# Opening loads spread over seven landing slots and two issuing queues, with the slot tables extended over the operand ring

A Trainium2 kernel in raw Bass, reviewed for correctness before it was run.

## The reference

~~~python
import numpy as np
import jax
import jax.numpy as jnp
def _softmax(x, axis=-1):
    return jax.nn.softmax(x, axis=axis)
def _gelu(x):
    return jax.nn.gelu(x, approximate=True)
def _silu(x):
    return jax.nn.silu(x)
def _sigmoid(x):
    return jax.nn.sigmoid(x)
def _layernorm(x, axis=-1, eps=1e-05):
    m = jnp.mean(x, axis=axis, keepdims=True)
    v = jnp.var(x, axis=axis, keepdims=True)
    return (x - m) / jnp.sqrt(v + eps)
def _scatter_add(tgt, idx, src, axis=0):
    return tgt.at[idx].add(src)
def _segment_sum(src, seg, n):
    return jax.ops.segment_sum(src, seg, n)
kernel_name = 'mk_cond_resid_d2_seqx_r4_52c477'
def setup_inputs(seed: int=0):
    np.random.seed(seed)
    _w = jnp.asarray
    def _rec_inputs():
        import jax
        import jax.numpy as jnp
        _rk = jax.random.key(seed)
        x = -0.000125 + 0.9999 * jax.random.normal(jax.random.fold_in(_rk, 1), (8, 256, 1024), jnp.float32)
        _lenS = 256 - jax.random.randint(jax.random.fold_in(_rk, 7), (8,), 0, max(1, 256 // 4) + 1, jnp.int32)
        _lenS2 = 256 - jax.random.randint(jax.random.fold_in(_rk, 8), (8,), 0, max(1, 256 // 4) + 1, jnp.int32)
        itok_B_0_7 = jax.random.randint(jax.random.fold_in(_rk, 11), (8,), 0, 8, jnp.int32)
        itok_B_0_15 = jax.random.randint(jax.random.fold_in(_rk, 12), (8,), 0, 16, jnp.int32)
        return (x, itok_B_0_7, itok_B_0_15)
    x, itok_B_0_7, itok_B_0_15 = _rec_inputs()
    def _L0_cond_setup():
        import jax, jax.numpy as jnp
        import numpy as np
        TOP_K = 2
        LANG_BIAS = 5.0
        SCALING = 32.0 / 16.0
        LANGUAGE_PAD_ID = -1
        key = jax.random.key(seed)
        ks = jax.random.split(key, 6)
        B, T, D, O, E, R = (4, 512, 1024, 1024, 8, 16)
        x = jax.random.normal(ks[0], (B, T, D), dtype=jnp.float32)
        language_ids = jax.random.randint(ks[1], (B,), 0, E).astype(jnp.int64)
        W = jax.random.normal(ks[2], (O, D), dtype=jnp.float32) * (1.0 / np.sqrt(D))
        Wr = jax.random.normal(ks[3], (E, D), dtype=jnp.float32) * (1.0 / np.sqrt(D))
        A = jax.random.normal(ks[4], (E, R, D), dtype=jnp.float32) * (1.0 / np.sqrt(D))
        Bm = jax.random.normal(ks[5], (O, R), dtype=jnp.float32) * 0.0
        Bm = jnp.broadcast_to(Bm, (E, O, R)) + jax.random.normal(ks[5], (E, O, R), dtype=jnp.float32) * 0.02
        return {'x': x, 'language_ids': language_ids, 'W': W, 'Wr': Wr, 'A': A, 'B': Bm}
    _L0_cond_all = _L0_cond_setup()
    _L0_cond_in = {k: v for k, v in _L0_cond_all.items() if k in ('W', 'Wr', 'A', 'B')}
    del _L0_cond_all
    def _L1_cond_setup():
        import jax, jax.numpy as jnp
        import numpy as np
        MAX_LORAS = 16
        IN, OUT = (1024, 1024)
        B, S = (8, 512)
        key = jax.random.key(seed)
        k1, k2, k3 = jax.random.split(key, 3)
        x = jax.random.normal(k1, (B, S, IN), dtype=jnp.float32)
        adapter_ids = jax.random.randint(k2, (B,), 0, MAX_LORAS)
        weight = jax.random.normal(k3, (MAX_LORAS, OUT, IN), dtype=jnp.float32) * 0.02
        return {'x': x, 'adapter_ids': adapter_ids, 'weight': weight}
    _L1_cond_all = _L1_cond_setup()
    _L1_cond_in = {k: v for k, v in _L1_cond_all.items() if k in ('weight',)}
    del _L1_cond_all
    return {'x': x, 'itok_B_0_7': itok_B_0_7, 'itok_B_0_15': itok_B_0_15, 'L0_cond_W': _L0_cond_in['W'], 'L0_cond_Wr': _L0_cond_in['Wr'], 'L0_cond_A': _L0_cond_in['A'], 'L0_cond_B': _L0_cond_in['B'], 'L1_cond_weight': _L1_cond_in['weight']}
def reference(x, itok_B_0_7, itok_B_0_15, L0_cond_W, L0_cond_Wr, L0_cond_A, L0_cond_B, L1_cond_weight):
    import jax
    import jax.numpy as jnp
    def _L0_cond_ref(x, language_ids, W, Wr, A, B):
        import jax, jax.numpy as jnp
        import numpy as np
        TOP_K = 2
        LANG_BIAS = 5.0
        SCALING = 32.0 / 16.0
        LANGUAGE_PAD_ID = -1
        base = jnp.einsum('btd,od->bto', x, W)
        E = Wr.shape[0]
        logits = jnp.einsum('btd,ed->bte', x.astype(jnp.float32), Wr.astype(jnp.float32))
        expert_targets = language_ids
        valid = expert_targets >= 0
        tgt = jnp.where(valid, expert_targets, 0)
        bias = jax.nn.one_hot(tgt, E, dtype=logits.dtype) * LANG_BIAS
        bias = jnp.where(valid[:, None], bias, 0.0)
        logits = logits + bias[:, None, :]
        topw, topi = jax.lax.top_k(logits, TOP_K)
        weights = jax.nn.softmax(topw, axis=-1)
        gates = jnp.sum(jax.nn.one_hot(topi, E, dtype=weights.dtype) * weights[..., None], axis=-2)
        gates = gates.astype(x.dtype)
        h = jnp.einsum('btd,erd->bter', x, A)
        lora_out = jnp.einsum('bter,bte,eor->bto', h, gates, B)
        return base + SCALING * lora_out
    def _L1_cond_ref(x, adapter_ids, weight):
        import jax, jax.numpy as jnp
        import numpy as np
        MAX_LORAS = 16
        IN, OUT = (1024, 1024)
        B, S = (8, 512)
        w = weight[adapter_ids]
        return jnp.einsum('bsi,boi->bso', x, w)
    x = x + _L0_cond_ref(x, itok_B_0_7, L0_cond_W, L0_cond_Wr, L0_cond_A, L0_cond_B)
    x = x + _L1_cond_ref(x, itok_B_0_15, L1_cond_weight)
    return x
_drawn_inputs = setup_inputs
def setup_inputs(seed=0):
    import zlib
    import numpy as np
    out = dict(_drawn_inputs(seed))
    spreads = {}
    factors = {'L0_cond_Wr': 4.977}
    for name, (base, spread) in spreads.items():
        noise = np.random.default_rng([zlib.crc32(name.encode()), seed]).standard_normal(out[name].shape)
        drawn = base * np.exp(spread * noise) if base else spread * noise
        out[name] = jnp.asarray(drawn.astype(out[name].dtype))
    for name, factor in factors.items():
        out[name] = (out[name] * factor).astype(out[name].dtype)
    return out
~~~

## The kernel before

This version passed the check below.

Parts that the change does not touch are left out, as marked.

~~~python
import concourse.bass as bass
from concourse import mybir
from contextlib import ExitStack
def cond_resid_kernel(nc, x, lang_ids, adapter_ids, w0, wr, a, b, w1, out):
    F32 = mybir.dt.float32
    F32R = mybir.dt.float32r
    I32 = mybir.dt.int32
    U32 = mybir.dt.uint32
    ALU = mybir.AluOpType
    ACT = mybir.ActivationFunctionType
    NB, T, D = x.shape
    E, R, _ = a.shape
    NA = w1.shape[0]
    P = 128
    Q = 4
    S = P // Q
    DQ = D // Q
    M = D // P
    HM = M // 2
    HALF = 512
    XT = HALF // P
    TT = T // P
    SPANS = NB * T // (2 * HALF)
    ER = E * R
    FC = ER + E
    LANG_BIAS = 5.0
    SCALING = 2.0
    GATE_STEPS = 10
    WARM = 44
    FILL = 12
    assert ER == P and M == 8 and T == 2 * P and SPANS == 2 and HALF == HM * P
    ORDER = (1, 2, 6, 7, 5, 4, 3)
    AT = {i: j for j, i in enumerate(ORDER)}
    QUARTERS = ("11", "22", "21", "12")
    ADDED = ("11", "22", "12")
    def product_end(s, i, r=HM - 1):
        first = 16 * (7 * s + AT[i])
        return first + HM * (r + 1) if s == 0 and i in (1, 2) else first + 12 + r + 1
    def k_end(s, i, k):
        return 16 * (7 * s + AT[i]) + HM * (k + 1)
    def x_item(s, h, t):
        return ("x", s, h, t)
    GROUPS = 3
    NW1 = NB * M
    L1_OUTS = NB * 2 * TT
    OUTS = 4
    KEPT = 4
    RAW = 3
    RAW1 = 5
    EARLY = 9
    EARLY_TURNS = 8
    LOADS = ([("a",)] + [x_item(0, 0, t) for t in range(XT)] + [("w", m) for m in range(HM)] +
             [x_item(0, 1, t) for t in range(XT)] + [("w", m) for m in range(HM, M)] + [("b",)] +
             [x_item(1, h, t) for h in range(2) for t in range(XT)])
    N_LOADS = len(LOADS)
    SLOT = {item: k % RAW for k, item in enumerate(LOADS)}
    for n in range(NW1):
        SLOT["w1", n] = (N_LOADS + n) % RAW if n < EARLY else (n - EARLY + RAW) % RAW1
    ALL_LOADS = LOADS + [("w1", n) for n in range(NW1)]
    TURN_AT = {item: k for k, item in enumerate(ALL_LOADS)}
    FILLS, BEFORE = {}, {}
    for s in range(RAW1):
        here = [item for item in ALL_LOADS if SLOT[item] == s]
        for k, item in enumerate(here):
            FILLS[item] = k + 1
            BEFORE[item] = here[k - 1] if k else None
    PIECES = [("xt", t) for t in range(XT)] + [("wt", r) for r in range(HM)]
    PIECES += [("x", 0, 6, t) for t in range(XT)] + [("u", 6, r) for r in range(HM)]
    PIECES += [("u", 7, r) for r in range(HM)] + [("x", 0, 7, k) for k in range(HM)] + [("b",)]
    for i in (5, 4, 3):
        PIECES += [("bd",)] if i == 4 else []
        PIECES += [("u", i, r) for r in range(HM)] + [("x", 0, i, k) for k in range(HM)]
    for i in ORDER:
        PIECES += [("x", 1, i, k) for k in range(HM)]
    PIECE_AT = {p: k for k, p in enumerate(PIECES)}
    RING = 8
    UNITS = []
    for s in range(SPANS):
        for i in ORDER:
            if s == 0 and i in (1, 2):
                continue
            for k in range(HM):
                UNITS += [(s, i, k, low) for low in range(2 if i in (1, 2, 6) else 1)]
    UNIT_AT = {u: n for n, u in enumerate(UNITS)}
    x_rows = x.rearrange("n t d -> (n t) d")
    out_rows = out.rearrange("n t d -> (n t) d")
    a_rows = a.rearrange("e r d -> (e r) d")
    w1_rows = w1.rearrange("n o i -> (n o) i")
    b_pairs = b.rearrange("(c e) (s k) r -> c s e (k r)", c=Q, s=S)
    x1_kept = nc.dram_tensor("x1_kept", [NB, P, M, T], F32, kind="Internal").ap()
    ctx = ExitStack()
    with ctx:
        def sb(name, shape, dt=F32):
            return ctx.enter_context(nc.sbuf_tensor(name, shape, dt))
        def sem(name):
            return ctx.enter_context(nc.semaphore(name))
        OP = HM * HALF
        W_SHAPE, X_SHAPE, RING_SHAPE = [P, 10 * OP], [P, M, D], [P, RING, HALF]
        with nc.sbuf_tensor("weights_f32", W_SHAPE, F32) as weights_f, \
                nc.sbuf_tensor("turned_w_f32", X_SHAPE, F32) as turned_wf, \
                nc.sbuf_tensor("tokens_f32", X_SHAPE, F32) as tokens_f, \
                nc.sbuf_tensor("ring_f32", RING_SHAPE, F32) as ring_f:
            pass
        weights, turned_w = sb("weights", W_SHAPE, F32R), sb("turned_w", X_SHAPE, F32R)
        tokens, ring = sb("tokens", X_SHAPE, F32R), sb("ring", RING_SHAPE, F32R)
        sums13 = sb("sums13", [P, HM, HALF])
        sums2 = sb("sums2", [P, HM, HALF])
        bT_hi, bT_lo = sb("bT_hi", [ER, D], F32R), sb("bT_lo", [ER, D], F32R)
        bd_hi, bd_lo = sb("bd_hi", [ER, HALF], F32R), sb("bd_lo", [ER, HALF], F32R)
        gT_hi, gT_lo = sb("gT_hi", [ER, 2, HALF], F32R), sb("gT_lo", [ER, 2, HALF], F32R)
        fac = sb("fac", [P, M, ER + S])
        raw = sb("raw", [P, RAW, D])
        stage = sb("stage", [P, 2, D])
        ident = sb("ident", [P, P])
        iota_i = sb("iota_i", [P, E], I32)
        iota_f = sb("iota_f", [P, E])
        lang_i = sb("lang_i", [P, NB], I32)
        lang_f = sb("lang_f", [P, NB])
        bias = sb("bias", [P, NB, E])
        adapters = sb("adapters", [1, NB], I32)
        GT = 2 * XT
# ... lines 122 to 130 left out
        banks = ctx.enter_context(nc.psum_tensor("banks", [P, 8, HALF], F32))
        PLACES = ("1h", "1l", "2h", "2l", "6l", "4h", "7h", "5h", "6h", "3h")
# ... lines 133 to 137 left out
        def quarter_w(i, r, of=turned_wf):
            return of[:, r + (HM if i in (4, 5) else 0), (HALF if i in (3, 4) else 0):][:, 0:HALF]
        def u_part(i, r, low):
            if low and i in (7, 5, 4, 3):
# ... lines 142 to 145 left out
        b_turned = weights_f[:, op_at("3h"):op_at("3h") + D]
        bd_sum = weights_f[:, op_at("3h") + D:op_at("3h") + D + HALF]
        def s2_sum(r):
            return sums2[:, r]
# ... lines 150 to 152 left out
        def half_x(h, t, last):
            return tokens_f[:, h * XT + t, last * HALF:(last + 1) * HALF]
        def own_place(i, k, of):
            h, m = {7: (1, k), 5: (0, k), 4: (0, HM + k), 3: (1, HM + k)}[i]
            return quarter_x(h, m, of)
        def unit(s, i, k, low, of=ring):
            return of[:, UNIT_AT[s, i, k, low] % RING].rearrange("p (t f) -> p t f", t=XT)
        def x_part(s, i, k, low):
            if s == 0 and i in (1, 2):
                return (early_lo if low else early_hi)[:, (HM if i == 2 else 0) + k].rearrange("p (t f) -> p t f", t=XT)
            if low and i in (7, 5, 4, 3):
                return own_place(i, k, tokens)
            return unit(s, i, k, low)
        assert [UNIT_AT[0, 6, k, low] for k in range(HM) for low in range(2)] == list(range(RING))
        def t2_by_tile(t, low):
            return ring[:, low::2, t * P:(t + 1) * P]
        def sides(p):
            kind = p[0]
            if kind == "xt":
                t = p[1]
                cut = slice(t * P, (t + 1) * P)
                return (tokens_f[:, t].rearrange("p (m f) -> p m f", m=M), early_hi[:, :, cut], early_lo[:, :, cut])
            if kind == "wt":
                r = p[1]
                pairs = weights[:, 0:4 * OP].rearrange("p (i l r f) -> p i l r f", i=2, l=2, r=HM)
                return (turned_wf[:, r].rearrange("p (i f) -> p i f", i=2), pairs[:, :, 0, r], pairs[:, :, 1, r])
            if kind == "b":
                return b_turned, bT_hi[:], bT_lo[:]
            if kind == "bd":
                return bd_sum, bd_hi[:], bd_lo[:]
            if kind == "u":
                _, i, r = p
                return s2_sum(r) if i == 6 else quarter_w(i, r), u_part(i, r, 0), u_part(i, r, 1)
            _, s, i, k = p
            if (s, i) == (0, 6):
                return t2_early[:, :, k * P:(k + 1) * P], t2_by_tile(k, 0), t2_by_tile(k, 1)
            if i in (1, 2):
                return quarter_x(0, (HM if i == 2 else 0) + k), unit(s, i, k, 0), unit(s, i, k, 1)
            src = unit(s, i, k, 1, ring_f) if i == 6 else own_place(i, k, tokens_f)
            return src, x_part(s, i, k, 0), x_part(s, i, k, 1)
        def main_bank(s, r):
            return banks[:, (4 * s + r) % 8, :]
        def side_bank(s, r):
            return banks[:, (4 * s + 4 + r) % 8, :]
        def feature_bank(s, h, t):
            return (0 if s else 4) + 2 * h + t // 2
        def features_of(s, h):
            at = feature_bank(s, h, 0)
            return banks[:, at:at + 2, 0:2 * FC]
        def gT_ps(s):
            at = 0 if s else 4
            return banks[:, at:at + 2, :]
        def kept_slot(e):
            return stage[:].rearrange("p a (b f) -> p (a b) f", b=2)[:, e % KEPT]
        wr_raw = sums2[:, 0, 0:2 * P]
        spare = stage[:].rearrange("p s f -> p (s f)")
        h_all = spare[:, 0:GT * FC].rearrange("p (j f) -> p j f", j=GT)
        def scratch(k):
            at = GT * FC + k * GT * E
            return spare[:, at:at + GT * E].rearrange("p (j e) -> p j e", j=GT)
        logits, top, hot1, hot2, gates = (scratch(k) for k in range(5))
        raw_loaded = [sem(f"raw_loaded{s}") for s in range(RAW1)]
        wr_loaded = sem("wr_loaded")
        lang_loaded = sem("lang_loaded")
        adapters_loaded = sem("adapters_loaded")
        wr_zeroed = sem("wr_zeroed")
        consts = sem("consts")
        ones_added = sem("ones_added")
        transposed = sem("transposed")
        fac_done = sem("fac_done")
        setup = sem("setup")
        t1_done = sem("t1_done")
        t2_done = sem("t2_done")
        t3_done = sem("t3_done")
        t4_done = sem("t4_done")
        s1_done = sem("s1_done")
        s2_done = sem("s2_done")
        s3_done = sem("s3_done")
        s4_done = sem("s4_done")
        bd_summed = sem("bd_summed")
        hi_done = sem("hi_done")
        lo_done = sem("lo_done")
        steps = sem("steps")
        featured = sem("featured")
        h_copied = sem("h_copied")
        gate_steps = sem("gate_steps")
        drop_ready = sem("drop_ready")
        second_ready = sem("second_ready")
        gated_ready = sem("gated_ready")
        gT_turned = sem("gT_turned")
        gT_hi_done = sem("gT_hi_done")
        gT_done = sem("gT_done")
        lora_done = sem("lora_done")
        p1_copied = sem("p1_copied")
        p1_added = sem("p1_added")
        u2_copied = sem("u2_copied")
        u3_copied = sem("u3_copied")
        summed_up = sem("summed_up")
        c21_copied = sem("c21_copied")
        kept = [sem(f"kept{s}") for s in range(KEPT)]
        x1_hi_done = sem("x1_hi_done")
        x1_ready = sem("x1_ready")
        x1_loaded = [sem(f"x1_loaded{s}") for s in range(2)]
        w1_hi_done = sem("w1_hi_done")
        w1_ready = sem("w1_ready")
        l1_ready = sem("l1_ready")
        l1_copied = sem("l1_copied")
        stored = [sem(f"stored{s}") for s in range(OUTS)]
        def quarter_at(s, quarter, r):
            return 16 * s + HM * QUARTERS.index(quarter) + r
        def added_at(s, quarter, r):
            return 12 * s + HM * ADDED.index(quarter) + r
        def featured_at(s, h, t):
            return GT * s + XT * h + t
        def w1_part(g, low):
            if g % GROUPS == 2:
                return turned_w[:, HM * low:HM * (low + 1)].rearrange("p s (m f) -> p (s m) f", m=2)
            at = 4 * OP * (g % GROUPS) + 2 * OP * low
            return weights[:, at:at + 2 * OP].rearrange("p (m f) -> p m f", m=M)
        def w1_dest(n, low):
            return w1_part(n // HM, low)[:, :, (n % HM) * P:(n % HM + 1) * P]
        W1_TURNS = 4
        TURN_SLOT = [n % 2 if n < EARLY_TURNS else (n - EARLY_TURNS + 2) % W1_TURNS for n in range(NW1)]
        TURN_BEFORE = [max((k for k in range(n) if TURN_SLOT[k] == TURN_SLOT[n]), default=None) for n in range(NW1)]
        def w1_turn(n):
            at = 8 * OP + TURN_SLOT[n] * D
            return weights_f[:, at:at + D]
        def x1_place(row, low, of=tokens):
            at = (row % 2) * XT + (0 if low else 2)
            return of[:, at:at + 2]
        def x1_landed(row):
            if row == 0:
                return x1_place(row, 1, tokens_f)
            if row == 1:
                return turned_wf[:, HM:HM + 2]
            return stage[:] if row % 2 == 0 else sums2[:].rearrange("p (s a) f -> p s (a f)", s=2)
        def x1_part(row, low):
            return x1_place(row, low).rearrange("p s (m f) -> p (s m) f", m=HM)
        def raw_tile(slot):
            return raw[:, slot] if slot < RAW else ring_f[:, 2 * (slot - RAW):2 * (slot - RAW) + 2]\
                .rearrange("p s f -> p (s f)")
        def l1_bank(o):
            return banks[:, (o + 4) % 8, :]
        block = ctx.enter_context(nc.Block())
        @block.sync
        def _(sp):
            def fill(item, rows):
                s = SLOT[item]
                for c in range(Q):
                    sp.dma_start(raw_tile(s)[c * S:(c + 1) * S, :].rearrange("p (q j) -> p q j", q=Q),
                                 rows[:, :, c * DQ:(c + 1) * DQ]).then_inc(raw_loaded[s], 16)
            def load(item):
                if BEFORE[item]:
                    sp.wait_ge(transposed, TURN_AT[BEFORE[item]] + 1)
                if item[0] == "b":
                    for c in range(Q):
                        sp.dma_start(raw_tile(SLOT[item])[c * S:(c + 1) * S, :].rearrange("p (e f) -> p e f", e=E // Q),
                                     b_pairs[c]).then_inc(raw_loaded[SLOT[item]], 16)
                elif item[0] == "a":
                    fill(item, a_rows[:, :].rearrange("(q s) d -> s q d", s=S))
                elif item[0] == "x":
                    t0 = item[1] * 2 * HALF + item[2] * HALF + item[3] * P
                    fill(item, x_rows[t0:t0 + P, :].rearrange("(q s) d -> s q d", s=S))
                else:
                    fill(item, w0.rearrange("(q m s) d -> m s q d", m=M, s=S)[item[1]])
            def load_w1(n):
                item = ("w1", n)
                if BEFORE[item]:
                    sp.wait_ge(transposed, TURN_AT[BEFORE[item]] + 1)
                else:
                    sp.wait_ge(steps, product_end(1, 3))
                fill(item, w1_rows[bass.ds(ids[n // M] * D, D), :].rearrange("(q m s) d -> m s q d", m=M, s=S)[n % M])
            for item in LOADS:
                load(item)
            sp.wait_ge(adapters_loaded, 16)
            ids = [sp.value_load(adapters[0:1, r:r + 1], min_val=0, max_val=NA - 1) for r in range(NB)]
            for n in range(NW1):
                load_w1(n)
        @block.gpsimd
        def _(pool):
            nc.gpsimd.memset(wr_raw, 0.0).then_inc(wr_zeroed, 1)
            nc.gpsimd.memset(ident[:], 0.0).then_inc(consts, 1)
            nc.gpsimd.iota(iota_i[:], [[1, E]], base=0, channel_multiplier=0).then_inc(consts, 1)
            pool.wait_ge(consts, 1)
            nc.gpsimd.affine_select(out=ident[:], in_=ident[:], compare_op=ALU.not_equal, fill=1.0, base=0,
                                    pattern=[[-1, P]], channel_multiplier=1).then_inc(consts, 1)
            pool.wait_ge(consts, 3)
            def add_ones(item):
                m = item[1] % M
                spot = raw_tile(SLOT[item]).rearrange("p (q j) -> p q j", q=Q)[:, :, m * S:(m + 1) * S]
                pool.wait_ge(raw_loaded[SLOT[item]], FILLS[item] * (Q * 16))
                nc.gpsimd.tensor_tensor(spot, spot, ident[:].rearrange("p (q j) -> p q j", q=Q), ALU.add)\
                    .then_inc(ones_added, 1)
            def make_t1(t):
                pool.wait_ge(transposed, TURN_AT[x_item(0, 1, t)] + 1)
                pool.wait_ge(featured, featured_at(0, 0, t) + 1)
                if t == 0:
                    pool.wait_ge(lo_done, PIECE_AT["wt", HM - 1] + 1)
                else:
                    pool.wait_ge(t2_done, t)
                nc.gpsimd.tensor_tensor(half_x(0, t, 0), half_x(1, t, 0), half_x(0, t, 0), ALU.subtract)\
                    .then_inc(t1_done, 1)
            for m in range(HM):
                add_ones(("w", m))
            make_t1(0)
            make_t1(1)
            make_t1(2)
            add_ones(("w", HM))
            make_t1(3)
            for r in range(1, HM):
                add_ones(("w", HM + r))
            def make_s1(r):
                pool.wait_ge(gate_steps, GATE_STEPS)
                a21, a22 = quarter_w(5, r), quarter_w(4, r)
                nc.gpsimd.tensor_tensor(a21, a21, a22, ALU.add).then_inc(s1_done, 1)
            for r in range(HM):
                make_s1(r)
            for n in range(NW1):
                add_ones(("w1", n))
        @block.vector
        def _(dve):
            def turn(item):
                src = raw_tile(SLOT[item])
                if item[0] == "w":
                    dve.wait_ge(ones_added, item[1] + 1)
                    dst = turned_wf[:, item[1]]
                else:
                    dve.wait_ge(raw_loaded[SLOT[item]], FILLS[item] * (Q * 16))
                if item[0] == "b":
                    dve.wait_ge(steps, product_end(0, 2))
# ... lines 383 to 437 left out
            def sum_bd():
                nc.vector.tensor_tensor(bd_sum, b_turned[:, 0:HALF], b_turned[:, HALF:D], ALU.subtract)\
                    .then_inc(bd_summed, 1)
            def make_s4(r):
# ... lines 442 to 444 left out
            def make_s3(r):
                dve.wait_ge(transposed, TURN_AT["w", HM + r] + 1)
                dve.wait_ge(lo_done, PIECE_AT["wt", r] + 1)
                a11, a21 = quarter_w(7, r), quarter_w(5, r)
                nc.vector.tensor_tensor(a11, a11, a21, ALU.subtract).then_inc(s3_done, 1)
# ... lines 450 to 497 left out
            def add_p1(s, r):
                dve.wait_ge(steps, product_end(s, 2, r))
                dve.wait_ge(p1_copied, HM * s + r + 1)
                nc.vector.tensor_tensor(sums13[:, r], side_bank(s, r), sums13[:, r], ALU.add).then_inc(p1_added, 1)
            def add_up(s, quarter, r):
                dve.wait_ge(lora_done, quarter_at(s, quarter, r) + 1)
                if quarter == "11":
                    dve.wait_ge(p1_added, HM * s + r + 1)
                elif quarter == "22":
                    dve.wait_ge(u3_copied, HM * s + r + 1)
                else:
                    dve.wait_ge(u2_copied, HM * s + r + 1)
                e = quarter_at(s, quarter, r)
                if e >= KEPT:
                    dve.wait_ge(kept[e % KEPT], e // KEPT * 16)
                part = (sums2 if quarter == "12" else sums13)[:, r]
                nc.vector.tensor_tensor(kept_slot(e), side_bank(s, r), part, ALU.add).then_inc(summed_up, 1)
            def x1_low(row):
                for j in range(2):
                    dve.wait_ge(x1_hi_done, 2 * row + j + 1)
                    nc.vector.tensor_tensor(x1_place(row, 1)[:, j], x1_landed(row)[:, j],
                                            x1_place(row, 0)[:, j].bitcast(F32), ALU.subtract).then_inc(x1_ready, 1)
            def turn_w1(n):
                item = ("w1", n)
                dve.wait_ge(ones_added, M + n + 1)
                if TURN_BEFORE[n] is not None:
                    dve.wait_ge(w1_ready, TURN_BEFORE[n] + 1)
                else:
                    dve.wait_ge(steps, product_end(1, 6 if TURN_SLOT[n] < 2 else 3))
                nc.vector.transpose(w1_turn(n).rearrange("p (m q s) -> p q m s", m=M, q=Q),
                                    raw_tile(SLOT[item]).rearrange("p (q m j) -> p q m j", q=Q, m=M))\
                    .then_inc(transposed, 1)
            def low_w1(n):
                dve.wait_ge(w1_hi_done, n + 1)
                nc.vector.tensor_tensor(w1_dest(n, 1), w1_turn(n).rearrange("p (m f) -> p m f", m=M),
                                        w1_dest(n, 0).bitcast(F32), ALU.subtract).then_inc(w1_ready, 1)
            turn(("a",))
            turn(x_item(0, 0, 0))
            dve.wait_ge(wr_loaded, Q * 16)
            nc.vector.transpose(fac[:, :, ER:ER + S], wr_raw.rearrange("p (m j) -> p m j", m=M)).then_inc(fac_done, 1)
            turn(x_item(0, 0, 1))
            low(("xt", 0))
            dve.wait_ge(consts, 3)
            nc.vector.tensor_copy(iota_f[:], iota_i[:]).then_inc(setup, 1)
            dve.wait_ge(lang_loaded, 16)
            nc.vector.tensor_copy(lang_f[:], lang_i[:]).then_inc(setup, 1)
            turn(x_item(0, 0, 2))
            dve.wait_ge(setup, 2)
            nc.vector.tensor_tensor(bias[:], iota_f[:].unsqueeze(1).to_broadcast([P, NB, E]),
                                    lang_f[:].unsqueeze(2).to_broadcast([P, NB, E]), ALU.is_equal).then_inc(setup, 1)
            low(("xt", 1))
            dve.wait_ge(setup, 3)
            nc.vector.tensor_scalar(bias[:], bias[:], LANG_BIAS, None, ALU.mult).then_inc(setup, 1)
            turn(x_item(0, 0, 3))
            low(("xt", 2))
            turn(("w", 0))
            low(("xt", 3))
            turn(("w", 1))
            low(("wt", 0))
            turn(("w", 2))
            low(("wt", 1))
            turn(("w", 3))
            low(("wt", 2))
            turn(x_item(0, 1, 0))
            low(("wt", 3))
            turn(x_item(0, 1, 1))
            make_t2(0, 0)
            turn(x_item(0, 1, 2))
            low(("x", 0, 6, 0))
            make_t2(0, 1)
            turn(x_item(0, 1, 3))
            low(("x", 0, 6, 1))
            make_t2(0, 2)
            turn(("w", 4))
            low(("x", 0, 6, 2))
            make_t2(0, 3)
            make_s3(0)
            make_s2(0)
            turn(("w", 5))
            low(("x", 0, 6, 3))
            make_s3(1)
            make_s2(1)
            low(("u", 6, 0))
            turn(("w", 6))
            make_s3(2)
            make_s2(2)
            low(("u", 6, 1))
            turn(("w", 7))
            make_s3(3)
            make_s2(3)
            low(("u", 6, 2))
            for t in range(XT):
                make_t3(0, t)
                if t == 0:
                    low(("u", 6, 3))
            lows("u", 7)
            for r in range(HM):
                make_s4(r)
            lows("x", 0, 7)
            dve.wait_ge(setup, 4)
            make_gates(0)
            add_p1(0, 0)
            add_p1(0, 1)
            turn(("b",))
            add_p1(0, 2)
            add_p1(0, 3)
            low(("b",))
            gT_low(0)
            def span(s):
                if s == 0:
                    lows("u", 5)
                low(("x", s, 5, 0))
                for r in range(HM):
                    add_up(s, "11", r)
                low(("x", s, 5, 1))
                low(("x", s, 5, 2))
# ... lines 614 to 633 left out
                for r in range(HM):
                    add_up(s, "22", r)
                if s == 0:
                    lows("u", 3)
                lows("x", s, 3)
                if s == 0:
                    for t in range(XT):
                        turn(x_item(1, 0, t))
                else:
                    low_w1(4)
                    turn_w1(6)
                    low_w1(5)
                    turn_w1(7)
                    low_w1(6)
                    low_w1(7)
            span(0)
            low(("x", 1, 1, 0))
            low(("x", 1, 1, 1))
            turn(x_item(1, 1, 0))
            for r in range(HM):
                add_up(0, "12", r)
            for t in range(1, XT):
                turn(x_item(1, 1, t))
            low(("x", 1, 1, 2))
            low(("x", 1, 1, 3))
            for t in range(XT):
                make_t1(1, t)
            make_gates(1)
            for t in range(XT):
                make_t3(1, t)
            lows("x", 1, 2)
            for k in range(HM):
                make_t2(1, k)
                make_t4(1, k)
                if k:
                    low(("x", 1, 6, k - 1))
            low(("x", 1, 6, 3))
            for r in range(HM):
                add_p1(1, r)
            lows("x", 1, 7)
            gT_low(1)
            span(1)
            x1_low(0)
            for r in range(HM):
                add_up(1, "12", r)
            x1_low(1)
            turn_w1(8)
            turn_w1(9)
            low_w1(8)
            for n in range(10, NW1):
                turn_w1(n)
                low_w1(n - 1)
                if n > M + 2 and n % M == 2:
                    x1_low(n // M)
            low_w1(NW1 - 1)
        @block.scalar
        def _(act):
            act.wait_ge(wr_zeroed, 1)
            for c in range(Q):
                act.dma_start(wr_raw[c * S:c * S + E, :], wr[:, c * DQ:(c + 1) * DQ]).then_inc(wr_loaded, 16)
            act.dma_start(lang_i[:], lang_ids.partition_broadcast(P)).then_inc(lang_loaded, 16)
            act.dma_start(adapters[:], adapter_ids.unsqueeze(0)).then_inc(adapters_loaded, 16)
            def high(p):
                kind = p[0]
                if kind == "xt":
                    act.wait_ge(transposed, TURN_AT[x_item(0, 0, p[1])] + 1)
                elif kind == "wt":
                    act.wait_ge(transposed, TURN_AT["w", p[1]] + 1)
                elif kind == "b":
                    act.wait_ge(transposed, TURN_AT["b",] + 1)
                elif kind == "bd":
                    act.wait_ge(bd_summed, 1)
                elif kind == "u":
                    _, i, r = p
                    if i == 6:
                        act.wait_ge(s2_done, r + 1)
                        act.wait_ge(steps, product_end(0, 1))
                    elif i == 7:
                        act.wait_ge(s3_done, r + 1)
                        act.wait_ge(steps, product_end(0, 1))
                    elif i == 5:
                        act.wait_ge(s1_done, r + 1)
                        act.wait_ge(steps, product_end(0, 2))
                    elif i == 4:
                        act.wait_ge(transposed, TURN_AT["w", HM + r] + 1)
                        act.wait_ge(t4_done, XT)
                    else:
                        act.wait_ge(s4_done, r + 1)
                        act.wait_ge(lo_done, PIECE_AT["bd",] + 1)
                else:
                    _, s, i, k = p
                    if i == 6:
                        act.wait_ge(t2_done, HM * s + k + 1)
                    elif i == 7:
                        act.wait_ge(t3_done, (s + 1) * XT)
                    elif i == 5:
                        act.wait_ge(t1_done, (s + 1) * XT)
                    elif i == 4:
                        act.wait_ge(t4_done, s * HM + (HM if s == 0 else k + 1))
                    else:
                        act.wait_ge(transposed, TURN_AT[x_item(s, 1 if i == 3 else 0, XT - 1)] + 1)
                    if UNIT_AT[s, i, k, 0] >= RING:
                        last = UNITS[UNIT_AT[s, i, k, 0] - RING]
                        act.wait_ge(steps, k_end(*last[0:3]))
                    if i in (1, 2):
                        last = UNITS[UNIT_AT[s, i, k, 1] - RING]
                        act.wait_ge(steps, k_end(*last[0:3]))
                nc.scalar.activation(sides(p)[1], sides(p)[0], ACT.Copy).then_inc(hi_done, 1)
            def highs(kind, *which):
                for r in range(HM):
                    high((kind, *which, r))
            def copy_h(s, h):
                act.wait_ge(featured, featured_at(s, h, XT - 1) + 1)
                if s:
                    for slot in range(KEPT):
                        act.wait_ge(kept[slot], HM * 16)
                nc.scalar.activation(h_all[:, h * XT:(h + 1) * XT, :].rearrange("p (k i) f -> p k (i f)", i=2),
                                     features_of(s, h), ACT.Copy).then_inc(h_copied, 1)
            def exponentials(s):
# ... lines 753 to 776 left out
            def keep(s, quarter, r):
                e = quarter_at(s, quarter, r)
                m = r + (HM if quarter[0] == "2" else 0)
                row = s * (NB // 2) + (HALF // T if quarter[1] == "2" else 0)
                if quarter == "21":
                    act.wait_ge(c21_copied, HM * s + r + 1)
                else:
                    act.wait_ge(summed_up, added_at(s, quarter, r) + 1)
                act.dma_start(x1_kept[row:row + HALF // T, :, m, :].rearrange("n p t -> p n t"),
                              kept_slot(e).rearrange("p (n t) -> p n t", t=T)).then_inc(kept[e % KEPT], 16)
            def keep_all(s, quarter):
# ... lines 788 to 794 left out
            def load_x1(row):
                if row < 2:
                    act.wait_ge(steps, product_end(1, 4))
                elif row == 3:
                    act.wait_ge(summed_up, added_at(1, "12", HM - 1) + 1)
                elif row >= 4:
                    act.wait_ge(x1_ready, 2 * (row - 1))
                for slot in range(KEPT):
# ... lines 803 to 805 left out
            def x1_high(row):
                act.wait_ge(x1_loaded[row % 2], (row // 2 + 1) * 16)
                if row == 1:
                    act.wait_ge(steps, product_end(1, 3))
                elif row >= 2:
                    act.wait_ge(l1_ready, (row - 1) * 2 * TT)
                for j in range(2):
                    nc.scalar.activation(x1_place(row, 0)[:, j], x1_landed(row)[:, j],
                                         ACT.Copy).then_inc(x1_hi_done, 1)
            def high_w1(n):
                g = n // HM
                act.wait_ge(transposed, TURN_AT["w1", n] + 1)
                if g < GROUPS:
                    act.wait_ge(steps, product_end(1, (2, 4, 3)[g]))
# ... lines 820 to 838 left out
            for t in range(XT):
                high(("xt", t))
            high(("wt", 0))
            high(("wt", 1))
            high(("wt", 2))
            copy_h(0, 0)
            high(("wt", 3))
            copy_p1(0, 0)
            copy_p1(0, 1)
# ... lines 848 to 912 left out
            for o in range(L1_OUTS):
# ... lines 914 to 918 left out
                if o == 0:
                    load_x1(2)
                elif last == 0 and row + 3 < NB:
                    load_x1(row + 3)
                elif last == 2 * TT - 1 and row + 2 < NB:
                    x1_high(row + 2)
            for s in range(OUTS):
                act.wait_ge(stored[s], L1_OUTS // OUTS * 16)
        @block.tensor
        def _(pe):
# ... lines 929 to 972 left out
            def first_products():
                for r in range(HM):
                    pe.wait_ge(lo_done, PIECE_AT["wt", r] + 1)
                    for k in range(HM):
                        step(0, 1, k, r, main_bank(0, r), True)
# ... lines 978 to 1019 left out
            for row in range(NB):
                pe.wait_ge(x1_ready, 2 * (row + 1))
                for j in range(2):
                    g = 2 * row + j
                    pe.wait_ge(w1_ready, (g + 1) * HM)
                    for t in range(TT):
                        o = g * TT + t
                        if o < HM:
                            pe.wait_ge(c21_copied, HM + o + 1)
                        elif o < 2 * HM:
                            pe.wait_ge(summed_up, added_at(1, "12", o - HM) + 1)
                        else:
# ... lines 1032 to 1040 left out
_INS = ['x', 'itok_B_0_7', 'itok_B_0_15', 'L0_cond_W', 'L0_cond_Wr', 'L0_cond_A', 'L0_cond_B', 'L1_cond_weight']
_OUTS = [((8, 256, 1024), 'float32')]
def kernel(**inputs):
# ... lines 1044 to 1049 left out
    for name in _INS:
        a = _np.ascontiguousarray(inputs[name])
        arrays[f"in_{name}_dram"] = a
        args.append(nc.dram_tensor(f"in_{name}_dram", a.shape, _mybir.dt.from_np(a.dtype), kind="ExternalInput").ap())
    for i, (shape, dtype) in enumerate(_OUTS):
        dt = _mybir.dt.from_np(_np.dtype(dtype))
        args.append(nc.dram_tensor(f"out_{i}_dram", shape, dt, kind="ExternalOutput").ap())
# ... lines 1057 to 1061 left out
~~~

## The change

The opening loads were limited by three raw slots and by one queue issuing four DMAs per item. The first seven items (`a`, four token tiles, two weight tiles) now each get their own slot. Four of those slots lie in the operand ring, which is idle at that point. SP and ACT each issue half of every front item, none of these loads waits for a transpose, and `low(("wt", 0))` moves ahead of `turn(("w", 1))` to feed the first product sooner.

~~~diff
--- before.py
+++ after.py
@@ -52,15 +52,16 @@
     LOADS = ([("a",)] + [x_item(0, 0, t) for t in range(XT)] + [("w", m) for m in range(HM)] +
              [x_item(0, 1, t) for t in range(XT)] + [("w", m) for m in range(HM, M)] + [("b",)] +
              [x_item(1, h, t) for h in range(2) for t in range(XT)])
     N_LOADS = len(LOADS)
-    SLOT = {item: k % RAW for k, item in enumerate(LOADS)}
+    FRONT = 7
+    SLOT = {item: k if k < FRONT else (k - FRONT) % RAW for k, item in enumerate(LOADS)}
     for n in range(NW1):
-        SLOT["w1", n] = (N_LOADS + n) % RAW if n < EARLY else (n - EARLY + RAW) % RAW1
+        SLOT["w1", n] = (N_LOADS - FRONT + n) % RAW if n < EARLY else (n - EARLY + RAW) % RAW1
     ALL_LOADS = LOADS + [("w1", n) for n in range(NW1)]
     TURN_AT = {item: k for k, item in enumerate(ALL_LOADS)}
     FILLS, BEFORE = {}, {}
-    for s in range(RAW1):
+    for s in range(FRONT):
         here = [item for item in ALL_LOADS if SLOT[item] == s]
         for k, item in enumerate(here):
             FILLS[item] = k + 1
             BEFORE[item] = here[k - 1] if k else None
@@ -210,9 +211,9 @@
         def scratch(k):
             at = GT * FC + k * GT * E
             return spare[:, at:at + GT * E].rearrange("p (j e) -> p j e", j=GT)
         logits, top, hot1, hot2, gates = (scratch(k) for k in range(5))
-        raw_loaded = [sem(f"raw_loaded{s}") for s in range(RAW1)]
+        raw_loaded = [sem(f"raw_loaded{s}") for s in range(FRONT)]
         wr_loaded = sem("wr_loaded")
         lang_loaded = sem("lang_loaded")
         adapters_loaded = sem("adapters_loaded")
         wr_zeroed = sem("wr_zeroed")
@@ -292,38 +293,42 @@
             return raw[:, slot] if slot < RAW else ring_f[:, 2 * (slot - RAW):2 * (slot - RAW) + 2]\
                 .rearrange("p s f -> p (s f)")
         def l1_bank(o):
             return banks[:, (o + 4) % 8, :]
+        def fill(engine, item, rows, parts=range(Q)):
+            s = SLOT[item]
+            for c in parts:
+                engine.dma_start(raw_tile(s)[c * S:(c + 1) * S, :].rearrange("p (q j) -> p q j", q=Q),
+                                 rows[:, :, c * DQ:(c + 1) * DQ]).then_inc(raw_loaded[s], 16)
+        def rows_of(item):
+            if item[0] == "a":
+                return a_rows[:, :].rearrange("(q s) d -> s q d", s=S)
+            if item[0] == "x":
+                t0 = item[1] * 2 * HALF + item[2] * HALF + item[3] * P
+                return x_rows[t0:t0 + P, :].rearrange("(q s) d -> s q d", s=S)
+            return w0.rearrange("(q m s) d -> m s q d", m=M, s=S)[item[1]]
         block = ctx.enter_context(nc.Block())
         @block.sync
         def _(sp):
-            def fill(item, rows):
-                s = SLOT[item]
-                for c in range(Q):
-                    sp.dma_start(raw_tile(s)[c * S:(c + 1) * S, :].rearrange("p (q j) -> p q j", q=Q),
-                                 rows[:, :, c * DQ:(c + 1) * DQ]).then_inc(raw_loaded[s], 16)
             def load(item):
                 if BEFORE[item]:
                     sp.wait_ge(transposed, TURN_AT[BEFORE[item]] + 1)
                 if item[0] == "b":
                     for c in range(Q):
                         sp.dma_start(raw_tile(SLOT[item])[c * S:(c + 1) * S, :].rearrange("p (e f) -> p e f", e=E // Q),
                                      b_pairs[c]).then_inc(raw_loaded[SLOT[item]], 16)
-                elif item[0] == "a":
-                    fill(item, a_rows[:, :].rearrange("(q s) d -> s q d", s=S))
-                elif item[0] == "x":
-                    t0 = item[1] * 2 * HALF + item[2] * HALF + item[3] * P
-                    fill(item, x_rows[t0:t0 + P, :].rearrange("(q s) d -> s q d", s=S))
-                else:
-                    fill(item, w0.rearrange("(q m s) d -> m s q d", m=M, s=S)[item[1]])
+                else:
+                    fill(sp, item, rows_of(item))
             def load_w1(n):
                 item = ("w1", n)
                 if BEFORE[item]:
                     sp.wait_ge(transposed, TURN_AT[BEFORE[item]] + 1)
                 else:
                     sp.wait_ge(steps, product_end(1, 3))
-                fill(item, w1_rows[bass.ds(ids[n // M] * D, D), :].rearrange("(q m s) d -> m s q d", m=M, s=S)[n % M])
-            for item in LOADS:
+                fill(sp, item, w1_rows[bass.ds(ids[n // M] * D, D), :].rearrange("(q m s) d -> m s q d", m=M, s=S)[n % M])
+            for item in LOADS[:FRONT]:
+                fill(sp, item, rows_of(item), (0, 1))
+            for item in LOADS[FRONT:]:
                 load(item)
             sp.wait_ge(adapters_loaded, 16)
             ids = [sp.value_load(adapters[0:1, r:r + 1], min_val=0, max_val=NA - 1) for r in range(NB)]
             for n in range(NW1):
@@ -551,10 +556,10 @@
             turn(x_item(0, 0, 3))
             low(("xt", 2))
             turn(("w", 0))
             low(("xt", 3))
+            low(("wt", 0))
             turn(("w", 1))
-            low(("wt", 0))
             turn(("w", 2))
             low(("wt", 1))
             turn(("w", 3))
             low(("wt", 2))
@@ -687,12 +692,18 @@
                     x1_low(n // M)
             low_w1(NW1 - 1)
         @block.scalar
         def _(act):
+            for item in LOADS[:2]:
+                fill(act, item, rows_of(item), (2, 3))
             act.wait_ge(wr_zeroed, 1)
             for c in range(Q):
                 act.dma_start(wr_raw[c * S:c * S + E, :], wr[:, c * DQ:(c + 1) * DQ]).then_inc(wr_loaded, 16)
+            for item in LOADS[2:4]:
+                fill(act, item, rows_of(item), (2, 3))
             act.dma_start(lang_i[:], lang_ids.partition_broadcast(P)).then_inc(lang_loaded, 16)
+            for item in LOADS[4:FRONT]:
+                fill(act, item, rows_of(item), (2, 3))
             act.dma_start(adapters[:], adapter_ids.unsqueeze(0)).then_inc(adapters_loaded, 16)
             def high(p):
                 kind = p[0]
                 if kind == "xt":
~~~

## The check

The check is the build for the chip, then a run in the instruction-level simulator with its race detector on. The run must end, and the outputs must be finite and agree with the reference within bounds. The ways it can end:

A. it passes
B. a data race: two accesses to the same memory (SBUF, PSUM or DRAM) that nothing orders, a PSUM bank conflict among them
C. a semaphore race: a wait that different increments can meet, or an increment or clear that is not ordered with a wait and can change what the wait sees
D. deadlock or hang: instructions wait on each other for ever, whether the build finds the cycle, the simulator stops, or the run times out
E. NaN or inf turns up in an output or on the way
F. wrong values: finite, but they differ from the reference by more than the check allows
G. a read of memory that was never written or still holds another tile's data, or an access out of bounds
H. the build refuses the kernel: no space, an operand or instruction that the hardware rules do not allow, or a check of the builder such as low-precision accumulation
I. the chip stops the program with an error

## The review, before the run

**Front slots.** `LOADS[:7]` is a, x(0,0,0..3), w0, w1, in slots 0 to 6. Slots 3 to 6 are `ring_f[:, 0:2]` through `ring_f[:, 6:8]`, which fits `RING = 8`. SP issues parts 0 and 1 and ACT parts 2 and 3, each adding 16 to `raw_loaded[s]`. Readers wait for `FILLS[item] * (Q * 16)` = 64, so all four parts are needed. Safe.

**First reuse of raw slots.** w2 takes slot 0 after `transposed` ≥ 1, w3 slot 1 after ≥ 2, and x(0,1,0) slot 2 after ≥ 3. Later loads keep the rotation of three: w4 is item 13, in slot 0 behind item 10. The first w1 tile gets (26 − 7) % 3 = 1, which continues the rotation. Safe.

**Ring handed to operands early.** The first operand writes are `high(("x", 0, 6, k))`. Before them ACT has run the `wt` pieces, the last of which waits for `transposed` ≥ 9. The transposes of slots 3 to 6 end at counts 4, 5, 6 and 7. The Pool's `add_ones` on w0 and w1 precedes those transposes through `ones_added`. Safe.

**Moved `low(("wt", 0))`.** It needs `hi_done` for that piece, which needs only `transposed` ≥ 6, already produced by `turn(("w", 0))`. The order of pieces in `lo_done` is unchanged. No cycle.

**ACT preamble.** The new DMAs need no wait, and the `wr_zeroed` wait still precedes the `wr_raw` DMAs. The `b` item is not in the front, so `rows_of` never sees it. Safe.

**Ring handed back to w1 loads.** This deserves the least trust. `SLOT["w1", n]` for n ≥ 9 is `(n - EARLY + RAW) % RAW1`, so w1 tile 9 lands in slot 3 (`ring_f[:, 0:2]`) and tile 10 in slot 4 (`ring_f[:, 2:4]`). Before the change these slots had no earlier occupant. `BEFORE` was None, and `load_w1` took the branch `sp.wait_ge(steps, product_end(1, 3))`, a wait for 16·13 + 16 = 224 steps.

Now slot 3 was first filled by x(0,0,2) and slot 4 by x(0,0,3). `BEFORE` is set, so the loads wait only for `transposed` ≥ 4 and ≥ 5, both met in the opening of the kernel. The `else` branch is dead for every n.

What lives in the ring then? Span 0 has 24 units. Span 1 has 8+8+8+4+4+4+4 = 40. Product 4 of span 1 owns units 56 to 59, which are ring places 0 to 3, exactly slots 3 and 4. ACT writes them in `high(("x", 1, 4, k))`, DVE reads them for the low parts, and PE reads them until `k_end(1, 4, 1)` = 200 for slot 3 and `k_end(1, 4, 3)` = 208 for slot 4.

Is another chain left? SP reaches tile 9 after tile 8, whose slot 0 waits for `transposed` ≥ 32, meaning `turn_w1(5)`. That turn needs `w1_ready` ≥ 4. Tiles 0 to 3 are group 0, whose high parts wait for the turns of their tiles and for `product_end(1, 2)`. In DVE order tile 5 is turned before tile 6, and before `lows("x", 1, 3)`. The visible waits on that path never include the end of product 4. The later `turn_w1(9)` does wait for `product_end(1, 3)`, but that orders the reader of the tile and not the DMA that writes it.

So the DMA writes of tiles 9 and 10, and the Pool's `add_ones` behind them, are unordered against ACT's writes and PE's reads of the same ring bytes. The sums could come out wrong too, but a race detector objects at the access itself. No count can get stuck: `raw_loaded[3]` reaches 128 as `FILLS` = 2 expects.

**Other points.** The extra semaphores are two. No new PSUM use, dtype or shape appears, and the ring was already a landing place through `ring_f`.

Chances: A 5%, B 86%, C 2%, D 2%, E 0.5%, F 3%, G 0.5%, H 0.5%, I 0.5%.

Forecast: B

## The result

The version failed with a data race.

~~~text
RaceCondition: Single-core race (core 0)
WRITE(ring_f32) without proper synchronization with prior op READ(ring) which is PE instruction #860, but this WRITE is only synchronized with PE instructions through #788. The current op is SDMA packets on HWDGE queue of SP (qSPDynamicHW) engines 0,1,2,3,4,5,6,7,8,9,10,11,12,13,14,15 (#126 on engine 0).
Prior Instruction I-4543 :  PE Matmult out=[dt.float32@banks_set+3584:[[4096, 128], [1, 512]]] in=[dt.float32r@ring_set:[[4096, 128], [1, 512]], dt.float32r@turned_w_set+7680:[[8192, 128], [1, 128]]] start_tensor_calc=False stop_tensor_calc=False tile_size=(128, 128) tile_position=(0, 0)  update:S[steps]++1
Current Instruction I-432 :  SP DMACopy out=[dt.float32@ring_f32_set:[[4096, 32], [256, 4], [1, 256]], R64[SP_bcreg0_lo:SP_bcreg0_hi]] in=[dt.float32@in_L1_cond_weight_dram_set:R[SP_tmp_430][[1024, 32], [262144, 4], [1, 256]], R64[SP_bcreg0_lo:SP_bcreg0_hi]] queue=qSPDynamicHW mode=Copy oob_is_err=True cce_op=AluOpType.bypass single_packet=False ant_dge_precooked=True  update:S[raw_loaded3]+=16
~~~

## The repair

A later version passed the same check. Against the failing version:

~~~diff
--- before.py
+++ after.py
@@ -314,22 +314,22 @@
                     sp.wait_ge(transposed, TURN_AT[BEFORE[item]] + 1)
                 if item[0] == "b":
                     for c in range(Q):
                         sp.dma_start(raw_tile(SLOT[item])[c * S:(c + 1) * S, :].rearrange("p (e f) -> p e f", e=E // Q),
                                      b_pairs[c]).then_inc(raw_loaded[SLOT[item]], 16)
                 else:
                     fill(sp, item, rows_of(item))
             def load_w1(n):
                 item = ("w1", n)
-                if BEFORE[item]:
+                if BEFORE[item] in LOADS[:FRONT]:
+                    sp.wait_ge(steps, product_end(1, 3))
+                else:
                     sp.wait_ge(transposed, TURN_AT[BEFORE[item]] + 1)
-                else:
-                    sp.wait_ge(steps, product_end(1, 3))
                 fill(sp, item, w1_rows[bass.ds(ids[n // M] * D, D), :].rearrange("(q m s) d -> m s q d", m=M, s=S)[n % M])
             for item in LOADS[:FRONT]:
                 fill(sp, item, rows_of(item), (0, 1))
             for item in LOADS[FRONT:]:
                 load(item)
             sp.wait_ge(adapters_loaded, 16)
             ids = [sp.value_load(adapters[0:1, r:r + 1], min_val=0, max_val=NA - 1) for r in range(NB)]
             for n in range(NW1):
                 load_w1(n)
~~~

## Why

**The fault.** The change gives the front items `x(0,0,2)` and `x(0,0,3)` slots 3 and 4, through `SLOT = {item: k if k < FRONT else (k - FRONT) % RAW ...}`. `raw_tile` maps these slots to `ring_f[:, 0:2]` and `ring_f[:, 2:4]`. Layer-1 weight tiles 9 and 10 already landed there, by `(n - EARLY + RAW) % RAW1`.

In the passing version nothing came before tiles 9 and 10 in those slots. `BEFORE[item]` was None, and `load_w1` took the branch `sp.wait_ge(steps, product_end(1, 3))`, which is 16·13 + 16 = 224 steps. That None was the signal that the slot was coming back from the operand ring.

With front items now in slots 3 and 4, `BEFORE` names the two token tiles. `load_w1` itself kept its test, so it waits for `transposed` ≥ 4 and ≥ 5, long since true. The `else` is never taken for any n. The ring's use in between is absent from `BEFORE`.

**How the message arises.**

- The write adds to `raw_loaded3`, reads `in_L1_cond_weight_dram` and starts at the beginning of `ring_f32`. It is part c = 0 of a weight tile in slot 3. The tile must be 9. The next in that slot, 14, waits for the turn of tile 9, which itself waits for `product_end(1, 3)`.
- The prior read takes ring place 0 and `turned_w_set+7680`. Since 7680 = 7·1024 + 512, `quarter_w` gives this only for i = 4, r = 3, and its 128 columns start at k = 0.
- Unit (1,4,0,0) is number 56, and 56 % 8 = 0. Its matmul brings `steps` to 192 + 4 = 196. Span 0's product 4 also uses place 0 (unit 16). It is excluded because tile 8, issued earlier on SP, waits for `transposed` ≥ 32. On the Vector engine that count comes after `turn_w1(0)`, which waits for `product_end(1, 6)` = 160.

So SP's furthest ordering against the Tensor engine came indirectly, through the wait for tile 8. By the tool that reaches PE instruction #788, short of #860.

**The repair.** `if BEFORE[item] in LOADS[:FRONT]:` selects exactly tiles 9 and 10 and gives them back the wait for 224 steps. The ring reads of product 4 end at 208, so both slots are covered. All other weight tiles keep the wait on `transposed`. The earlier turn of the token tile is implied, because the whole chain up to the products depends on it. This is a cure: it restores an ordering by completed matmuls. Nothing else in the diff differs in behaviour; the two branches are only exchanged. The split of the front loads over SP and ACT, and the moved `low(("wt", 0))`, stay as the change made them.

**Not settled.** The message covers tile 9 against a Tensor engine read. Whether ACT's writes of the same places were unordered too, what #788 is, and whether tile 10 would have been reported next are not shown. Whether the output would have been wrong is not shown either.

## On a chip

Harm is possible: the code lets a weight DMA land in ring bytes that product 4 has still to read, so sums could take weight data for tokens without any error. The Trainium skill's architecture page ("Trainium Architecture — The Big Picture") says engines run in parallel, ordered only by semaphores, and calls unsynchronised access to one memory a real hazard. Whether the DMA would in fact arrive early enough is a matter of timing that nothing shown measures.

## The review in hindsight

The forecast was right, and the tile in the message is one of the two it named. The deciding step was to ask what the enlarged slot table does to a test for None: "Now slot 3 was first filled by x(0,0,2) and slot 4 by x(0,0,3)", and from there that "The `else` branch is dead for every n". It then counted the ring's units, 56 to 59 for product 4 of span 1, and looked for a substitute ordering through tile 8 before concluding that none was visible. The tool's addresses agree with unit 56 and with slot 3.

One statement went further than its evidence. The review says the DMAs are "unordered against ACT's writes and PE's reads". The message confirms only a Tensor engine read. The Vector engine's place for `turn_w1(5)` lies in lines left out, so an ordering against ACT's writes through the low parts of product 4 could not be excluded. The forecast did not depend on it.

## What to carry to other kernels

When a table of previous occupants gains entries, look for code that uses "no previous occupant" as a condition; here it silently chose the wait. A wait on the last occupant listed in one table need not cover another life that the memory has under another name in between. For each reuse, list every user of the bytes across all aliases, and check that the waits order the new write after each of them, on every engine.
